# A change to a kernel

A Trainium2 kernel in raw Bass. Each change is traced through the code before it is run; then its result is given, and at the end why.

## The inputs

From the reference program:

~~~python
kernel_name = 'mk_early_fusion_d1_tok_img2048_r4_60660c'
~~~

The reference program's inputs, by name, type and shape:

~~~text
x: float32 [8, 192, 64, 2]
txt: float32 [8, 128, 512]
L0_tok_log_dt: float32 [192]
L0_tok_B_ri: float32 [192, 64, 2]
L0_tok_inv_A_real: float32 [192, 64]
L0_tok_A_imag: float32 [192, 64]
L0_attn_Wq: float32 [512, 512]
L0_attn_Wk: float32 [128, 512]
L0_attn_Wv: float32 [128, 512]
L0_attn_Wo: float32 [512, 512]
L0_attn_bo: float32 [512]
L0_ffn_w_gate: float32 [2048, 512]
L0_ffn_w_up: float32 [2048, 512]
L0_ffn_w_down: float32 [512, 2048]
~~~

## The kernel

This version passes the check below. Parts that the changes do not touch are left out, as marked.

~~~python
import math
from contextlib import ExitStack
import concourse.bass as bass
from concourse import mybir
F32 = mybir.dt.float32
BF16 = mybir.dt.bfloat16
I32 = mybir.dt.int32
ACT = mybir.ActivationFunctionType
ALU = mybir.AluOpType
AX = mybir.AxisListType
NB = 8
NH = 192
NS = 64
L = 512
TXT = 128
SEQ = NH + TXT
ROUND = 1.5 * 2.0 ** 23
# ... lines 18 to 21 left out
        self.eng, self.sem, self.n, self.base = eng, sem, 0, 0
# ... lines 23 to 28 left out
class Mem:
# ... lines 30 to 33 left out
    def ps(self, name, shape, dt=F32):
        return self.ctx.enter_context(self.nc.psum_tensor(self.phase + name, shape, dt))
    def sem(self, name):
        return self.ctx.enter_context(self.nc.semaphore(self.phase + name))
def identities(nc, P):
    m = Mem(nc)
    with m.ctx:
        s = m.sem("id_step")
        with nc.Block() as block:
            @block.gpsimd
            def _(pool):
# ... lines 45 to 49 left out
                nc.gpsimd.tensor_copy(P["identb"][:], P["ident"][:]).then_inc(s, 1)
# ... lines 51 to 59 left out
def ssm_phase(nc, I, P):
# ... lines 61 to 66 left out
    with m.ctx:
# ... lines 68 to 102 left out
        s_tx = m.sem("x_transposed")
# ... lines 104 to 129 left out
        with nc.Block() as block:
# ... lines 131 to 154 left out
            def _(pool):
                for s, step in enumerate((8, 1, 64)):
                    nc.gpsimd.iota(lvi[:, s, :], pattern=[[step, 8]], base=0, channel_multiplier=0).then_inc(s_iota, 1)
# ... lines 158 to 169 left out
            def _(dve):
                link = Chain(dve, s_dve)
                tt = nc.vector.tensor_tensor
                ts = nc.vector.tensor_scalar
# ... lines 174 to 201 left out
                tt(S(FC), S(T2), S(R1), ALU.subtract).then_inc(s_d2a, 1)
# ... lines 203 to 205 left out
                tt(t3[:], t3[:], tb[:, 0], ALU.subtract).then_inc(s_d2a, 1)
# ... lines 207 to 232 left out
                link(ts(S(GIM), S(T1), 2.0, None, ALU.mult))
                nc.vector.tensor_copy(sm[0:64, G1, :], sm[0:64, GRE, :])
                ts(sm[64:128, G1, :], sm[64:128, GIM, :], -1.0, None, ALU.mult)
                ts(sm[0:64, G2, :], sm[0:64, GIM, :], -1.0, None, ALU.mult)
                link(ts(sm[64:128, G2, :], sm[64:128, GRE, :], -1.0, None, ALU.mult))
# ... lines 238 to 244 left out
                link(tt(GA, GA, g2, ALU.add))
# ... lines 246 to 248 left out
                tt(GB, GB, g2, ALU.subtract).then_inc(s_gb, 1)
# ... lines 250 to 278 left out
            def _(act):
                A = nc.scalar.activation
                act.wait_ge(ld, 16 * 6)
                A(dt[:], dt[:], ACT.Exp).then_inc(s_a2d, 1)
                for j in range(2):
                    act.wait_ge(s_tp, j + 1)
                    nc.scalar.copy(prm[:, 2 * j:2 * j + 2, :], PS[j][:, 0:2 * NH].rearrange("p (q h) -> p q h", q=2)).then_inc(s_prm, 1)
                act.wait_ge(s_prm, 1)
                A(S(EA), prm[:, 0, :], ACT.Exp).then_inc(s_a2d, 1)
                act.wait_ge(s_zr, 2)
                for i, step in enumerate((8, 1, 64)):
                    for j in range(8):
                        A(e3[:, i, :, j], S(ZR), ACT.Exp, scale=float(step * j))
                def copy_weights(n):
# ... lines 293 to 297 left out
                    A(dst, src, ACT.Copy, scale=0.25 if name == "wqT" else 1.0).then_inc(s_ac, 1)
                act.wait_ge(s_d2a, 1)
                A(S(EX), S(ZR), ACT.Exp).then_inc(s_kc, 2)
                A(S(TH), S(ZR), ACT.Tanh, scale=0.5).then_inc(s_act, 1)
                A(S(SY), S(F1), ACT.Sin, scale=TURN)
                A(S(CY), S(FC), ACT.Sin, scale=TURN)
                A(S(SH), S(FH), ACT.Sin, scale=TURN).then_inc(s_a2d, 1)
                for n in range(5):
                    copy_weights(n)
                def sum_piece(n):
# ... lines 308 to 310 left out
                    A(junk[:], stg[:, 4 * slot(n):4 * slot(n) + 4, :].rearrange("p t l -> p (t l)"), ACT.Abs,
                      accum_out=P["acc"][:, n // 4, n % 4:n % 4 + 1]).then_inc(s_abs, 1)
                act.wait_ge(s_d2a, 2)
                A(tb[:, 1, 1:3], t3[:, 1:3], ACT.Sin, scale=TURN)
                A(tb[64:128, 0, 0], t3[64:128, 0], ACT.Sin, scale=TURN)
                A(tb[0:64, 1, 0], t3[0:64, 0], ACT.Sin, scale=-TURN).then_inc(s_act, 1)
                act.wait_ge(s_act, 2)
                A(t3[:], t3[:], ACT.Abs).then_inc(s_act, 1)
                act.wait_ge(s_act, 3)
                A(tb[:, 0, 1:3], t3[:, 1:3], ACT.Sin, scale=-TURN, bias=P["cst"][:, 2:3]).then_inc(s_a2d, 1)
                A(tb[0:64, 0, 0], t3[0:64, 0], ACT.Sin, scale=-TURN, bias=P["cst"][0:64, 2:3])
                A(tb[64:128, 1, 0], t3[64:128, 0], ACT.Sin, scale=-TURN, bias=P["cst"][64:128, 2:3]).then_inc(s_a2d, 1)
# ... lines 323 to 326 left out
                def copy_kernel(k, u):
                    act.wait_ge(s_k, k * 2 + u + 3)
                    nc.scalar.copy(KC[:, bass.ds(k * 2 * KSTEP + u * KSTEP, KSTEP), :],
# ... lines 330 to 337 left out
                for q in range(1, 16, 2):
                    act.wait_ge(s_tr, q + 1)
                    nc.scalar.copy(H0.rearrange("p t (a b) -> p b t a", a=NA)[:, 4 * q:4 * q + 4],
                                   PS[q % 8][0:HP, :].rearrange("p (b t a) -> p b t a", b=4, t=16)).then_inc(s_h0[1], 1)
            @block.tensor
            def _(pe):
                T = nc.tensor.transpose
                pe.wait_ge(ld, 16 * 6)
                for j in range(4):
# ... lines 347 to 349 left out
                    for hh in range(HH):
                        ins = T(PS[j // 2][:, (j % 2) * NH + hh * HP:(j % 2) * NH + (hh + 1) * HP],
# ... lines 352 to 355 left out
                for v in range(2):
                    for t in range(12):
                        ins = T(PS[2 + 3 * v + t // 4][:, 128 * (t % 4):128 * (t % 4) + 128],
# ... lines 359 to 361 left out
                for n in range(10):
# ... lines 363 to 368 left out
                    for c in range(4):
                        ins = T(PK[n % 2][:, 128 * c:128 * c + 128], stg[:, n, 128 * c:128 * c + 128], P["ident"][:])
# ... lines 371 to 385 left out
                for q in range(16):
                    if q >= 8:
                        pe.wait_ge(s_h0[q % 2], (q - 8) // 2 + 1)
                    for b in range(4):
                        ins = T(PS[q % 8][0:HP, 128 * b:128 * b + 128], KC[:, :, 4 * q + b], P["ident"][:])
                    ins.then_inc(s_tr, 1)
class Count:
    def __init__(self, m, name, n):
        self.sem, self.n = m.sem(name), n
    def this(self, b, k=None):
        return (b + 1) * self.n + (self.n if k is None else k)
    def last(self, b, k=None):
        return b * self.n + (self.n if k is None else k)
def give_credits(nc, counts):
    with nc.Block() as block:
        @block.vector
        def _(dve):
            for c in counts:
                dve.sem_inc(c.sem, c.n)
def attention_phase(nc, I, P, h0d, xhd, D_, h1d):
# ... lines 406 to 416 left out
    with m.ctx:
# ... lines 418 to 440 left out
        ST = [m.ps(f"ST{i}", [128, 2, 512]) for i in range(2)]
        R = m.ps("R", [128, 2, 512])
        OA = m.ps("OA", [128, 512])
        PJ = m.ps("PJ", [128, 512])
# ... lines 445 to 448 left out
        qb = [t[:].rearrange("p c t -> p (c t)").bitcast(BF16)[:, 0:2048] for t in aT]
# ... lines 450 to 475 left out
        s_q = m.sem("quantised")
        s_t = m.sem("transposed")
        s_e = m.sem("copied")
        C = lambda name, n: Count(m, name, n)
        each = lambda name, n, k=NP: [C(f"{name}{i}", n) for i in range(k)]
        c_x, c_r = C("x_loaded", 32), C("residual_loaded", 32)
        c_xp, c_xT = C("x_transposed", 4), C("x_copied", 4)
        c_pj = C("projected", 5)
        c_q1, c_r1, c_q2, c_q3 = C("part1", 5), C("rest1", 5), C("part2", 5), C("part3", 5)
        c_vp, c_v = C("values_projected", 1), C("values_copied", 1)
        c_qd = each("parts_stored", 16, NP + 1)
        c_kl, c_ql = C("key_stack_loaded", 48), each("query_stack_loaded", 48)
        c_m, c_mr = C("scores_rows", NT * NP), C("maxima", NT * NP)
        c_mt, c_nm, c_sh = C("maxima_transposed", NP), C("shifts_split", 2 * NP), each("shifts_loaded", 32)
        c_s, c_e = C("scores", 10 * NP), C("exps", 10 * NP)
        c_av, c_oe = C("values_weighted", 8), C("outputs_copied", 8)
        c_os, c_ol, c_ul = each("outputs_stored", 32, 2), each("outputs_loaded", 32, 2), each("sums_loaded", 32, 2)
        c_rc = C("sums_inverted", NP)
        c_an = C("attention_normalised", NP)
        c_wo, c_h1, c_hs = C("out_projected", 3), C("h1_ready", 3), C("h1_stored", 32)
# ... lines 496 to 499 left out
        def batches(eng, step):
            step(0, 0, lambda d: 0 <= d < NB)
            with eng.Fori(0, (NB - 4) // 2) as i:
                for u in range(2):
                    step(i * 2 + 1 + u, 1 - u, lambda d: True)
            for b in range(NB - 3, NB + 1):
                step(b, b % 2, lambda d: 0 <= b + d < NB)
        def wait_moved(eng, c, b, p, before=0):
# ... lines 508 to 511 left out
        with nc.Block() as block:
            @block.sync
            def _(sp):
                def load_x(b):
                    bb = bass.ds(b, 1)
                    wait(sp, c_xp, c_xp.last(b))
                    sp.dma_start(xb[0:96, 0:2, :], xhd[bb, 0:NH, :].rearrange("o (k p) l -> (o p) k l", p=96)).then_inc(c_x.sem, 16)
                    sp.dma_start(xb[:, 2, :], xhd[bb, NH:, :].rearrange("o p l -> (o p) l")).then_inc(c_x.sem, 16)
                def load_residual(b):
                    bb = bass.ds(b, 1)
                    wait(sp, c_hs, c_hs.last(b))
# ... lines 523 to 528 left out
                def store_parts(b, n):
                    wait(sp, c_q3, c_q3.this(b, n + 1))
                    if n == 0:
                        wait(sp, c_kl, c_kl.last(b))
                    else:
                        wait(sp, c_ql[n - 1], c_ql[n - 1].last(b))
                    sp.dma_start(D_["parts"][n].rearrange("s x t -> x s t"), qp[:, n, :, :]).then_inc(c_qd[n].sem, 16)
                def load_queries(b, p):
                    wait(sp, c_s, c_s.last(b, 10 * p + 10))
# ... lines 538 to 542 left out
                def load_keys(b, par):
                    wait(sp, c_s, c_s.last(b, 0))
# ... lines 545 to 548 left out
                def load_shifts(b, p):
                    wait(sp, c_nm, c_nm.this(b, 2 * p + 2))
                    for n, part in enumerate((n1, n2)):
                        if n:
                            wait(sp, c_an, c_an.last(b, p + 1))
# ... lines 554 to 559 left out
                def load_outputs(b, par, p, last):
                    if last:
# ... lines 562 to 566 left out
                def step(b, par, has):
                    for p in range(NP):
                        b3, par3, p3, k3 = group(b, par, p, 3)
                        b1, par1, p1, k1 = group(b, par, p, 1)
                        bo, paro, po, ko = group(b, par, p, -2)
                        if has(ko):
                            load_outputs(bo, paro, po, not has(k1))
                        if has(k1):
                            load_shifts(b1, p1)
                        if has(k3):
                            load_queries(b3, p3)
                        if p and has(1):
                            store_parts(b + 1, p + 1)
                        if p == 0 and has(1):
                            store_parts(b + 1, 0)
                        if has(-1 if p == 0 else 0):
                            store_outputs(*((b - 1, 3) if p == 0 else (b, p - 1)))
                        if p == 0 and has(1):
                            load_keys(b + 1, 1 - par)
                            store_parts(b + 1, 1)
                        if p == 0 and has(-1):
                            load_residual(b - 1)
                        if p == 2 and has(2):
                            if not has(-1):
                                sp.wait_ge(s_xo, 16 * (NB - 2))
                            load_x(b + 2)
                    if has(-1):
                        store_h1(b - 1)
# ... lines 595 to 610 left out
                batches(sp, step)
                wait(sp, c_hs, c_hs.this(NB - 1))
            @block.tensor
            def _(pe):
                mm = nc.tensor.matmul
                def rows(b, par, p, i):
# ... lines 617 to 620 left out
                    for k in range(2):
                        t = 2 * i + k
                        wait(pe, c_mr, c_mr.this(b, NT * p + t - 1))
                        mm(R[:, k, 0:SEQ], qsf[p][0:KR, 128 * t:128 * t + 128], ks[par][0:KR, 2 * p + t // 10, :], start=True, stop=True).then_inc(c_m.sem, 1)
# ... lines 625 to 628 left out
                def scores(b, par, p, unit):
# ... lines 630 to 634 left out
                    for h in range(2):
                        for gp in ((kind // 2,) if kind < 4 else (0, 1)):
# ... lines 637 to 639 left out
                            ins = mm(o, ks[par][:, g, c0:c0 + cn], qs[p][:, GRP * gp + 2 * u + h, :], start=True, stop=True)
                    ins.then_inc(c_s.sem, 1)
                def weighted(b, par, p, gp, ch, behind_shifts):
# ... lines 643 to 651 left out
                    for j in range(GRP):
                        if ch < 2:
                            mm(OA[32 * j:32 * j + 32, 0:SEQ], vt[par][:, ch, g, :], pr[p % 2][:, 2 * gp + ch, j, :], start=(ch == 0), stop=False)
                        else:
                            ins = mm(OA[32 * j:32 * j + 32, 0:SEQ], vt[par][64 * gp:64 * gp + 64, 2, g, :],
# ... lines 657 to 659 left out
                def transpose_x(b, c, has_before):
                    if c == 0:
                        wait(pe, c_x, c_x.this(b))
                        if has_before:
                            wait(pe, c_h1, c_h1.this(b - 3))
                    else:
                        wait(pe, c_xT, c_xT.this(b, c))
                    for s, (t0, tn) in enumerate(TOK):
                        ins = nc.tensor.transpose(PJ[:, t0:t0 + tn], xb[0:tn, s, 128 * c:128 * c + 128], P["ident"][0:tn, 0:tn])
                    ins.then_inc(c_xp.sem, 1)
                def project(b, n, c, has_before=False):
# ... lines 671 to 680 left out
                    ins = mm(PJ[:, 0:SEQ], w, xT[:, c, :], start=(c == 0), stop=(c == 3))
                    if c == 3:
                        ins.then_inc(c_pj.sem, 1)
                def values(b, i):
# ... lines 685 to 688 left out
                    for c in range(4):
                        ins = mm(PJ[p0:p0 + cn, 128 * ch:128 * ch + 128], xT[:, c, c0:c0 + cn], P["wvT"][:, c, :], start=(c == 0), stop=(c == 3))
                    if i == 3:
                        ins.then_inc(c_vp.sem, 1)
                def project_out(b, par, s, c, has_after):
# ... lines 694 to 701 left out
                    ins = mm(PJ[0:tn, :], aT[par][:, c, t0:t0 + tn], P["woT"][:, c, :], start=(c == 0), stop=(c == 3))
                    if c == 3:
                        ins.then_inc(c_wo.sem, 1)
                def step(b, par, has):
                    for p in range(NP):
# ... lines 707 to 710 left out
                        T = lambda c: has(1) and transpose_x(b + 1, c, has(-1))
# ... lines 712 to 715 left out
                        for unit in range(10):
# ... lines 717 to 722 left out
                            if p == 0:
                                if unit == 0:
                                    T(0)
                                elif unit == 1:
                                    W(0, 0), W(0, 1), T(1)
                                elif unit == 2:
                                    W(0, 2), T(2)
                                elif unit == 3:
                                    T(3)
# ... lines 732 to 777 left out
                def piece(n):
                    pe.wait_ge(s_q, n + 1)
                    if n >= 2:
                        pe.wait_ge(s_e, n - 1)
                    for c in range(4):
                        for t in range(4):
                            ins = nc.tensor.transpose(PT[n % 2][:, 512 * c + 128 * t:512 * c + 128 * t + 128],
                                                      qb[n % 2][:, 512 * t + 128 * c:512 * t + 128 * c + 128], P["identb"][:])
                    ins.then_inc(s_t, 1)
                pe.wait_ge(s_tot, 1)
                mm(OA[:, 0:3], ones[:], tot[:], start=True, stop=True).then_inc(s_pm, 1)
# ... lines 789 to 809 left out
                pe.wait_ge(s_e, 8)
                batches(pe, step)
            @block.scalar
            def _(act):
                def copy_x(b, c):
                    wait(act, c_xp, c_xp.this(b, c + 1))
                    nc.scalar.copy(xT[:, c, :], PJ[:, 0:SEQ]).then_inc(c_xT.sem, 1)
                def part1(b, n):
                    wait(act, c_qd[n], c_qd[n].last(b))
                    wait(act, c_pj, c_pj.this(b, n + 1))
                    nc.scalar.copy(qp[:, n, 0, :], PJ[:, 0:SEQ]).then_inc(c_q1.sem, 1)
                def part2(b, n):
                    wait(act, c_r1, c_r1.this(b, n + 1))
                    nc.scalar.copy(qp[:, n, 1, :], rr[:]).then_inc(c_q2.sem, 1)
                def values(b, par):
                    wait(act, c_vp, c_vp.this(b))
                    nc.scalar.copy(vt[par][:, :, :, 0:16], PJ[:, 0:384].rearrange("p (s g d) -> p s g d", s=3, g=KVH)).then_inc(c_v.sem, 1)
                def copy_outputs(b, p, gp):
# ... lines 828 to 830 left out
                    nc.scalar.copy(os_[p % 2][:, gp, :], OA[:, 0:SEQ]).then_inc(c_oe.sem, 1)
                def step(b, par, has):
                    for p in range(NP):
                        bw, parw, pw, kw = group(b, par, p, -1)
                        O = lambda gp: has(kw) and copy_outputs(bw, pw, gp)
                        T = lambda c: has(1) and copy_x(b + 1, c)
                        A1 = lambda n: has(1) and part1(b + 1, n)
                        A2 = lambda n: has(1) and part2(b + 1, n)
                        for unit in range(10):
                            n = 10 * p + unit
                            if has(0):
                                if unit == 0:
                                    wait(act, c_av, c_av.last(b, 6 + 2 * p) if p < 2 else c_av.this(b, 2 * (p - 1)))
# ... lines 844 to 846 left out
                            if p == 0:
                                if unit == 2:
                                    O(0)
                                if unit < 4:
                                    T(unit)
# ... lines 852 to 879 left out
                def load_piece(n):
                    if n >= SLOTS:
                        act.wait_ge(s_q, n - SLOTS + 1)
                    act.dma_start(stg[:, n % SLOTS, :].rearrange("p (i f) -> p i f", i=4), weights_piece(I, n)).then_inc(s_ld[n % SLOTS], 16)
                def round_piece(n):
                    act.wait_ge(s_ld[n % SLOTS], 16 * (n // SLOTS + 1))
                    w = n // 4
                    nc.scalar.activation(stg[:, n % SLOTS, :], stg[:, n % SLOTS, :], ACT.Identity,
                                         scale=P["inv"][:, w:w + 1], bias=P["cst"][:, 0:1]).then_inc(s_r, 1)
                def normalise_text(c):
                    nc.scalar.activation(TX[:, c, :], TX[:, c, :], ACT.Identity, scale=rs[:, c:c + 1], bias=nb[:, c:c + 1]).then_inc(s_nr, 1)
                def normalise_rows(c):
                    for k in range(2):
                        n = NB * (k + 1) + c
                        nc.scalar.activation(H0[:, NB * k + c, :], H0[:, NB * k + c, :], ACT.Identity,
                                             scale=rs[0:96, n:n + 1], bias=nb[0:96, n:n + 1]).then_inc(s_nr, 1)
# ... lines 896 to 900 left out
                for v in vt:
                    nc.scalar.activation(v[:, :, :, 16:32], P["ident"][:, 0:1].unsqueeze(2).unsqueeze(3).to_broadcast([128, 3, KVH, 16]),
                                         ACT.Copy, scale=0.0, bias=1.0)
                act.wait_ge(s_tot, 1)
                nc.scalar.activation(P["acc"][:, 0, 0:1], P["cst"][:, 2:3], ACT.Exp)
# ... lines 906 to 950 left out
                batches(act, step)
            @block.gpsimd
            def _(pool):
                tt = nc.gpsimd.tensor_tensor
                def part3(b, n):
                    wait(pool, c_q2, c_q2.this(b, n + 1))
                    tt(qp[:, n, 2, :], rr[:], qp[:, n, 1, :], ALU.subtract).then_inc(c_q3.sem, 1)
# ... lines 958 to 961 left out
                def step(b, par, has):
                    for p in range(NP):
                        bo, paro, po, ko = group(b, par, p, -2)
                        if has(1):
                            part3(b + 1, p + 1 if p else 0)
                        if p == 0 and has(1):
                            part3(b + 1, 1)
                        if has(ko):
                            normalise(bo, paro, po)
                def rstd(g):
                    pool.wait_ge(s_var, g + 1)
                    v, r = GROUPS[g](mvg[:, :, :, 1]), GROUPS[g](rsg)
                    nc.gpsimd.tensor_scalar(r, v, LN_EPS, None, ALU.add).then_inc(s_ve, 1)
# ... lines 975 to 978 left out
                rstd(0)
                rstd(1)
                part3(0, 0)
                part3(0, 1)
                rstd(2)
                for n in range(2, 5):
                    part3(0, n)
                batches(pool, step)
            @block.vector
            def _(dve):
                tt = nc.vector.tensor_tensor
                def rest1(b, n):
                    wait(dve, c_q1, c_q1.this(b, n + 1))
                    wait(dve, c_q3, c_q3.this(b, n))
                    tt(rr[:], PJ[:, 0:SEQ], qp[:, n, 0, :], ALU.subtract).then_inc(c_r1.sem, 1)
                def maximum(b, p, i):
                    if i == 0:
                        wait(dve, c_mt, c_mt.this(b, p - 1) if p >= 2 else c_mt.last(b, p + 3))
# ... lines 997 to 999 left out
                def shifts(b, p):
                    wait(dve, c_mt, c_mt.this(b, p + 1))
                    wait(dve, c_sh[(p - 2) % NP], c_sh[(p - 2) % NP].this(b) if p >= 2 else c_sh[p + 2].last(b))
# ... lines 1003 to 1005 left out
                    nc.vector.scalar_tensor_tensor(c[:], MT, -1.0, a[:], ALU.mult, ALU.subtract).then_inc(c_nm.sem, 1)
# ... lines 1007 to 1013 left out
                def add_residual(b, s):
# ... lines 1015 to 1018 left out
                    tt(ho[0:tn, s, :], PJ[0:tn, :], ho[0:tn, s, :], ALU.add).then_inc(c_h1.sem, 1)
                def step(b, par, has):
                    for p in range(NP):
                        br, parr, pr_, kr = group(b, par, p, 2)
                        bm, parm, pm, km = group(b, par, p, 1)
                        bo, paro, po, ko = group(b, par, p, -2)
                        for unit in range(10):
                            if has(kr):
                                maximum(br, pr_, unit)
                            if unit == 0 and has(km):
                                shifts(bm, pm)
                            if has(1) and (p, unit) in ((0, 6), (1, 5), (2, 5), (3, 4)):
                                rest1(b + 1, (0, 2, 3, 4)[p])
                            if unit >= 6 and has(ko):
                                invert(bo, po, unit - 6)
                            if p == 0 and unit == 9 and has(1):
                                rest1(b + 1, 1)
                            if p == 3 and unit == 7 and has(-1):
                                add_residual(b - 1, 1)
                        if p >= 2 and has(-1):
                            add_residual(b - 1, 2 * p - 4)
                def moments(t):
                    nc.vector.bn_stats(st[0:96, t, :], H0[:, t - NB, :]).then_inc(s_bn, 1)
                def aggregate(ts):
                    for t in ts:
# ... lines 1044 to 1049 left out
                def quantise(n):
                    dve.wait_ge(s_r, n + 1)
                    if n >= 2:
                        dve.wait_ge(s_t, n - 1)
                    nc.vector.tensor_scalar(qb[n % 2], stg[:, n % SLOTS, :], ROUND, 1.0, ALU.subtract, ALU.min).then_inc(s_q, 1)
                def copy_out(n):
                    dve.wait_ge(s_t, n + 1)
                    r = n % 4
                    nc.vector.tensor_scalar(P["gT" if n < 4 else "uT"][:, :, 512 * r:512 * r + 512],
                                            PT[n % 2].rearrange("p (c x) -> p c x", c=4), -1.0, None, ALU.max).then_inc(s_e, 1)
# ... lines 1060 to 1062 left out
                moments(NB)
                moments(2 * NB)
# ... lines 1065 to 1068 left out
                nc.vector.tensor_scalar(P["ws"][:], OA[:, 0:3], 1.0 / (2048 * 512), LN_EPS, ALU.mult, ALU.add).then_inc(s_ws, 1)
# ... lines 1070 to 1072 left out
                for k in range(3):
# ... lines 1074 to 1076 left out
                    ins = nc.vector.tensor_scalar(xb[0:pt, k, :], src, mv[0:pt, t, 0:1], rs[0:pt, t:t + 1], ALU.subtract, ALU.mult)
# ... lines 1078 to 1080 left out
                for t in rest[:9]:
                    moments(t)
# ... lines 1083 to 1085 left out
                for t in rest[9:]:
                    moments(t)
# ... lines 1088 to 1108 left out
                            if unit == 3:
                                quantise(5)
                            elif unit == 4:
                                copy_out(4)
                            elif unit == 6:
                                quantise(6)
                            elif unit == 7:
                                copy_out(5)
                            elif unit == 9:
                                copy_out(6)
                        elif unit == 1:
                            quantise(7)
                        elif unit == 6:
                            copy_out(7)
                batches(dve, step)
def ffn_phase(nc, I, P, h1d, out):
    NTI, HID = NB * SEQ // 128, 2048
    m = Mem(nc, "ffn_")
    with m.ctx:
        two = lambda name, shape, dt=F32: [m.sb(f"{name}{i}", shape, dt) for i in range(2)]
        ha, hf, hc = two("ha", [128, L]), two("hf", [128, L]), two("hc", [128, L])
        xq, xqT = two("xq", [128, L], BF16), two("xqT", [128, 4, 128], BF16)
        stt = two("st", [128, 6])
        sc = two("sc", [128, 16])
        sg = two("sg", [128, 512])
        hid = two("hid", [128, HID])
        hq, hqT = two("hq", [128, HID], BF16), two("hqT", [128, 16, 128], BF16)
        oo = two("oo", [128, L])
        mh = m.sb("mh", [128, 1])
        dT = m.sb("dT", [128, 16, 512], BF16)
        bo = m.sb("bo", [128, L])
        stg = P["room"][:, 0:4 * 2048].rearrange("p (r f) -> p r f", r=4)
        qb = [m.sb(f"qb{i}", [128, 2048], BF16) for i in range(2)]
        s_bo = m.sem("bias_loaded")
        s_ld = [m.sem(f"down_piece_loaded{r}") for r in range(4)]
        s_r = m.sem("down_rounded_plus")
# ... lines 1145 to 1171 stand in the diff
            with eng.Fori(0, (NTI - 4) // 2) as i:
                for u in range(2):
                    step(i * 2 + 2 + u, i + 1, u, lambda d: True)
            for t in range(NTI - 2, NTI + 2):
                step(t, t // 2, t % 2, lambda d: 0 <= t + d < NTI)
# ... lines 1177 to 1189 stand in the diff
                    if has(0):
                        if has(-2):
                            sp.wait_ge(c_o.sem, c_o.this(t - 2))
                        sp.dma_start(hf[par][:], h1d[bass.ds(t * 128, 128), :]).then_inc(cf[par].sem, 16)
                    if has(-2):
# ... lines 1195 to 1200 stand in the diff
            @block.gpsimd
            def _(pool):
                nc.gpsimd.memset(mh[:], -0.5)
                pool.wait_ge(s_bo, 16)
                def step(t, half, par, has):
                    if has(2):
                        s = lambda k: sc[par][:, k:k + 1]
                        pool.wait_ge(ca[par].sem, ca[par].this(half + 1))
                        nc.gpsimd.tensor_tensor(ha[par][:], ha[par][:], bo[:], ALU.add).then_inc(c_ab.sem, 1)
                    if has(0):
                        pool.wait_ge(cf[par].sem, cf[par].this(half))
                        nc.gpsimd.tensor_tensor(hf[par][:], hf[par][:], bo[:], ALU.add).then_inc(c_fb.sem, 1)
                    if has(2):
                        pool.wait_ge(c_ag.sem, c_ag.this(t + 2))
                        nc.gpsimd.tensor_tensor(s(VE), s(VAR), s(VE), ALU.add).then_inc(c_ve.sem, 1)
                        pool.wait_ge(c_ve.sem, c_ve.this(t + 2))
                        nc.gpsimd.tensor_tensor(s(RS), s(VE), mh[:], ALU.pow).then_inc(c_rs.sem, 1)
                        nc.gpsimd.tensor_tensor(hc[par][:], ha[par][:], s(MEAN).to_broadcast([128, L]), ALU.subtract).then_inc(c_ce.sem, 1)
                steps(pool, step)
            @block.tensor
            def _(pe):
                mm, T = nc.tensor.matmul, nc.tensor.transpose
                def gate_up(t, par, n):
                    pe.wait_ge(c_mu.sem, c_mu.this(t, n - 1) if n >= 2 else c_mu.last(t, n + 3))
                    for ps, w in ((PG, "gT"), (PU, "uT")):
# ... lines 1226 to 1291 stand in the diff
                            act.wait_ge(c_ih.sem, c_ih.this(t))
# ... lines 1293 to 1328 stand in the diff
                ts, tt, stn = nc.vector.tensor_scalar, nc.vector.tensor_tensor, nc.vector.scalar_tensor_tensor
                def moments(t, par):
                    dve.wait_ge(c_ab.sem, c_ab.this(t))
                    nc.vector.bn_stats(stt[par][:], ha[par][:]).then_inc(c_ch.sem, 1)
# ... lines 1333 to 1339 stand in the diff
                        dve.wait_ge(c_ch.sem, c_ch.this(t, k))
                    def row_steps():
                        dve.wait_ge(c_ce.sem, c_ce.this(t))
                        link(nc.vector.tensor_reduce(s(AM), hc[par][:], axis=AX.X, op=ALU.max, apply_absolute_value=True), 2)
                        dve.wait_ge(c_rs.sem, c_rs.this(t))
                        link(ts(s(SX), s(AM), s(RS), 1.0 / 127.0, ALU.mult, ALU.mult), 3)
                        link(ts(s(SX), s(SX), LN_EPS, None, ALU.add), 4)
                        link(nc.vector.reciprocal(s(IX), s(SX)), 5)
                        link(tt(s(IX), s(IX), s(RS), ALU.mult), 6)
# ... lines 1349 to 1392 stand in the diff
                        dve.wait_ge(c_hch.sem, c_hch.this(t, 1))
                        ts(s(SH), s(AM2), 1.0 / 127.0, LN_EPS, ALU.mult, ALU.add).then_inc(c_hch.sem, 1)
                        dve.wait_ge(c_hch.sem, c_hch.this(t, 2))
                        nc.vector.reciprocal(s(IH), s(SH)).then_inc(c_ih.sem, 1)
                        tt(s(SHD), s(SH), P["ws"][:, 2:3], ALU.mult)
                    if has(2):
                        moments(t + 2, par)
                steps(dve, step)
def program(nc, I, out):
    P = {}
    h0d = nc.dram_tensor("h0_scratch", (NB, NH, L), F32, kind="Internal").ap()
    xhd = nc.dram_tensor("xh_scratch", (NB, SEQ, L), F32, kind="Internal").ap()
    h1d = nc.dram_tensor("h1_scratch", (NB * SEQ, L), F32, kind="Internal").ap()
    D_ = {"parts": [nc.dram_tensor(f"parts_scratch{n}", (3, 128, SEQ), BF16, kind="Internal").ap() for n in range(5)],
          "outs": [nc.dram_tensor(f"outs_scratch{p}", (2, 128, SEQ), F32, kind="Internal").ap() for p in range(4)]}
    m = Mem(nc)
    with m.ctx:
        P["ident"] = m.sb("ident", [128, 128])
        P["identb"] = m.sb("identb", [128, 128], BF16)
        P["cst"] = m.sb("cst", [128, 3])
        P["ws"] = m.sb("ws", [128, 3])
        P["inv"] = m.sb("inv", [128, 3])
        P["acc"] = m.sb("acc", [128, 3, 4])
        P["st"] = m.sb("st", [128, 24, 6])
        P["room"] = m.sb("room", [128, (16 + NB) * L])
        P["H0"] = P["room"][0:96, 0:16 * L].rearrange("p (t l) -> p t l", l=L)
        P["TX"] = P["room"][:, 16 * L:].rearrange("p (t l) -> p t l", l=L)
        for name, n in (("wqT", 512), ("wkT", 128), ("wvT", 128), ("woT", 512)):
            P[name] = m.sb(name, [128, 4, n])
        identities(nc, P)
        ssm_phase(nc, I, P)
        P["gT"] = m.sb("gT", [128, 4, 2048], BF16)
        P["uT"] = m.sb("uT", [128, 4, 2048], BF16)
        attention_phase(nc, I, P, h0d, xhd, D_, h1d)
        ffn_phase(nc, I, P, h1d, out.rearrange("b s l -> (b s) l"))
# ... lines 1428 to 1445 left out
~~~

## The check

Each version is built for the chip and then run in the instruction-level simulator with its race detector on. The run must end, and the outputs must be finite and agree with the reference within bounds. A version can fail by a data race, a semaphore race, a deadlock, NaN or inf, wrong values, a read of memory that it has not written, or a refusal by the build. The simulator fills memory that was never written with NaN and refuses most reads of bytes that still belong to an earlier tile.

## Change 1, to the kernel above

~~~diff
--- before.py
+++ after.py
@@ -1145,27 +1145,24 @@
         s_qm = m.sem("down_clipped_above")
         s_q = m.sem("down_quantised")
         s_t = m.sem("down_transposed")
-        s_e = [m.sem("down_copied_dve"), m.sem("down_copied_act")]
         PG = [m.ps(f"PG{i}", [128, 512]) for i in range(2)]
         PU = [m.ps(f"PU{i}", [128, 512]) for i in range(2)]
-        PX = m.ps("PX", [128, 8, 128], BF16)
-        PH = [m.ps(f"PH{i}", [128, 8, 128], BF16) for i in range(2)]
-        PD = m.ps("PD", [128, 512])
+        PD = [m.ps(f"PD{i}", [128, 512]) for i in range(2)]
         MEAN, VAR, RS, AM, SX, IX, SXG, SXU, AM2, SH, IH, SHD, VE = range(13)
         C = lambda name, n: Count(m, name, n)
         ca = [C("norm_rows_loaded0", 16), C("norm_rows_loaded1", 16)]
         cf = [C("sum_rows_loaded0", 16), C("sum_rows_loaded1", 16)]
         co = [C("out_stored0", 16), C("out_stored1", 16)]
-        c_ch, c_ag, c_ve, c_rs, c_ce = C("norm_chain", 7), C("moments", 1), C("var_eps", 1), C("rstd", 1), C("centred", 1)
+        c_ch, c_ag, c_ve, c_rs, c_ce = C("norm_chain", 6), C("moments", 1), C("var_eps", 1), C("rstd", 1), C("centred", 1)
         c_ab, c_fb = C("norm_rows_biased", 1), C("sum_rows_biased", 1)
-        c_xq, c_xt, c_xe = C("x_quantised", 1), C("x_transposed", 1), C("x_copied", 1)
+        c_xr, c_xc, c_xq, c_xe = C("x_rounded_plus", 1), C("x_rounded", 1), C("x_quantised", 1), [C("x_transposed0", 16), C("x_transposed1", 16)]
         c_gu, c_si, c_mu = C("gate_up", 4), C("silu", 4), C("hidden", 4)
         c_hch, c_ih = C("hidden_chain", 2), C("hidden_scale", 1)
         c_ht1, c_ht2 = C("h_rounded_plus", 2), C("h_rounded", 2)
-        c_htp, c_hc = C("h_transposed", 2), [C("h_copied0", 1), C("h_copied1", 1)]
+        c_hc = [[C(f"h_transposed{p}{h}", 16) for h in range(2)] for p in range(2)]
         c_dn, c_o = C("down", 1), C("out_ready", 1)
-        give_credits(nc, ca + cf + co + [c_ch, c_ag, c_ve, c_rs, c_ce, c_ab, c_fb, c_xq, c_xt, c_xe, c_gu, c_si, c_mu, c_hch, c_ih,
-                                         c_ht1, c_ht2, c_htp, c_dn, c_o] + c_hc)
+        give_credits(nc, ca + cf + co + [c_ch, c_ag, c_ve, c_rs, c_ce, c_ab, c_fb, c_xr, c_xc, c_xq, c_gu, c_si, c_mu, c_hch, c_ih,
+                                         c_ht1, c_ht2, c_dn, c_o] + c_xe + c_hc[0] + c_hc[1])
         def steps(eng, step):
             for t in (-2, -1, 0, 1):
                 step(t, t // 2, t % 2, lambda d: 0 <= t + d < NTI)
@@ -1177,13 +1174,26 @@
         with nc.Block() as block:
             @block.sync
             def _(sp):
+                def transpose_x(t, half, par, reused):
+                    sp.wait_ge(c_xq.sem, c_xq.this(t))
+                    if reused:
+                        sp.wait_ge(c_gu.sem, c_gu.this(t - 2))
+                    sp.dma_start(xqT[par][:], xq[par][:], transpose=True).then_inc(c_xe[par].sem, 16)
+                def transpose_hidden(t, half, par, h, reused):
+                    if h == 0 and reused:
+                        sp.wait_ge(c_dn.sem, c_dn.this(t - 2))
+                    sp.wait_ge(c_ht2.sem, c_ht2.this(t, h + 1))
+                    sp.dma_start(hqT[par][:, 8 * h:8 * h + 8, :], hq[par][:, 1024 * h:1024 * h + 1024], transpose=True).then_inc(c_hc[par][h].sem, 16)
                 def step(t, half, par, has):
+                    prev = half if par else half - 1
                     if has(2):
                         if has(0):
                             sp.wait_ge(c_xq.sem, c_xq.this(t))
                         sp.dma_start(ha[par][:], h1d[bass.ds((t + 2) * 128, 128), :]).then_inc(ca[par].sem, 16)
                         if not has(1):
                             sp.dma_start(bo[:], I["bo"].partition_broadcast(128)).then_inc(s_bo, 16)
+                    if has(-1):
+                        transpose_hidden(t - 1, prev, 1 - par, 0, has(-3))
                     if has(1) and not has(0):
                         for r in range(4):
                             sp.dma_start(stg[:, r, :].rearrange("p (i f) -> p i f", i=4), weights_piece(I, 8 + r)).then_inc(s_ld[r], 16)
@@ -1195,6 +1205,14 @@
                         if not has(0):
                             sp.wait_ge(c_o.sem, c_o.this(t - 2))
                         sp.dma_start(out[bass.ds((t - 2) * 128, 128), :], oo[par][:]).then_inc(co[par].sem, 16)
+                    if has(0) and not has(-1):
+                        for r in range(4):
+                            sp.wait_ge(s_q, r + 1)
+                            sp.dma_start(dT[:, :, 128 * r:128 * r + 128], qb[r % 2][:], transpose=True).then_inc(s_t, 16)
+                    if has(1):
+                        transpose_x(t + 1, half + par, 1 - par, has(-1))
+                    if has(-1):
+                        transpose_hidden(t - 1, prev, 1 - par, 1, has(-3))
                 steps(sp, step)
                 for c in co:
                     sp.wait_ge(c.sem, c.this(NTI // 2 - 1))
@@ -1226,66 +1244,33 @@
                         for c in range(4):
                             ins = mm(ps[n % 2][:], xqT[par][:, c, :], P[w][:, c, 512 * n:512 * n + 512], start=(c == 0), stop=(c == 3))
                     ins.then_inc(c_gu.sem, 1)
-                def transpose_hidden(t, par, h):
-                    pe.wait_ge(c_ht2.sem, c_ht2.this(t, h + 1))
-                    pe.wait_ge(c_hc[h].sem, c_hc[h].last(t))
-                    for c in range(8):
-                        k = 8 * h + c
-                        ins = T(PH[h][:, c, :], hq[par][:, 128 * k:128 * k + 128], P["identb"][:])
-                    ins.then_inc(c_htp.sem, 1)
+                def down(t, half, par, h, reused=False):
+                    pe.wait_ge(c_hc[par][h].sem, c_hc[par][h].this(half))
+                    if h == 0 and reused:
+                        pe.wait_ge(c_o.sem, c_o.this(t - 2))
+                    for k in range(8 * h, 8 * h + 8):
+                        ins = mm(PD[par][:], hqT[par][:, k, :], dT[:, k, :], start=(k == 0), stop=(k == 15))
+                    if h == 1:
+                        ins.then_inc(c_dn.sem, 1)
                 def step(t, half, par, has):
-                    if has(-1) and not has(-2):
-                        for e in s_e:
-                            pe.wait_ge(e, 4)
+                    prev = half if par else half - 1
                     if has(0):
-                        pe.wait_ge(c_xe.sem, c_xe.this(t))
+                        pe.wait_ge(c_xe[par].sem, c_xe[par].this(half))
                         gate_up(t, par, 0)
                     if has(-2):
-                        down(t - 2, par, 1)
+                        down(t - 2, half - 1, par, 1)
                     if has(0):
-                        for n in (1, 2):
+                        for n in (1, 2, 3):
                             gate_up(t, par, n)
-                            if not has(-1):
-                                down_piece(n - 1)
                     if has(-1):
-                        transpose_hidden(t - 1, 1 - par, 0)
-                    if has(0):
-                        gate_up(t, par, 3)
-                        if not has(-1):
-                            down_piece(2)
-                    if has(1):
-                        pe.wait_ge(c_xq.sem, c_xq.this(t + 1))
-                        pe.wait_ge(c_xe.sem, c_xe.this(t))
-                        for c in range(4):
-                            ins = T(PX[:, c, :], xq[1 - par][:, 128 * c:128 * c + 128], P["identb"][:])
-                        ins.then_inc(c_xt.sem, 1)
-                    if has(0) and not has(-1):
-                        down_piece(3)
-                    if has(-1):
-                        down(t - 1, 1 - par, 0)
-                        transpose_hidden(t - 1, 1 - par, 1)
-                def down(t, par, h):
-                    pe.wait_ge(c_hc[h].sem, c_hc[h].this(t))
-                    if h == 0:
-                        pe.wait_ge(c_o.sem, c_o.this(t - 1))
-                    for k in range(8 * h, 8 * h + 8):
-                        ins = mm(PD[:], hqT[par][:, k, :], dT[:, k, :], start=(k == 0), stop=(k == 15))
-                    if h == 1:
-                        ins.then_inc(c_dn.sem, 1)
-                def down_piece(r):
-                    pe.wait_ge(s_q, r + 1)
-                    for h in range(2):
-                        if r:
-                            pe.wait_ge(s_e[h], r)
-                        for c in range(8):
-                            k = 8 * h + c
-                            ins = T(PH[h][:, c, :], qb[r % 2][:, 128 * k:128 * k + 128], P["identb"][:])
-                        ins.then_inc(s_t, 1)
+                        if not has(-2):
+                            pe.wait_ge(s_t, 64)
+                        down(t - 1, prev, 1 - par, 0, has(-3))
                 steps(pe, step)
             @block.scalar
             def _(act):
                 A = nc.scalar.activation
-                def round_hidden(t, par, k):
+                def round_hidden(t, half, par, k):
                     h = slice(1024 * (k // 2), 1024 * (k // 2) + 1024)
                     if k % 2 == 0:
                         if k == 0:
@@ -1293,36 +1278,30 @@
                         A(hid[par][:, h], hid[par][:, h], ACT.Identity, scale=sc[par][:, IH:IH + 1], bias=P["cst"][:, 0:1]).then_inc(c_ht1.sem, 1)
                     else:
                         act.wait_ge(c_ht1.sem, c_ht1.this(t, k // 2 + 1))
+                        act.wait_ge(c_hc[par][k // 2].sem, c_hc[par][k // 2].last(half))
                         A(hq[par][:, h], hid[par][:, h], ACT.Identity, bias=P["cst"][:, 1:2]).then_inc(c_ht2.sem, 1)
-                def copy_hidden(t, par, h):
-                    act.wait_ge(c_htp.sem, c_htp.this(t, h + 1))
-                    nc.scalar.copy(hqT[par][:, 8 * h:8 * h + 8, :], PH[h][:]).then_inc(c_hc[h].sem, 1)
+                def round_x(t, par):
+                    act.wait_ge(c_ch.sem, c_ch.this(t, 6))
+                    A(hc[par][:], hc[par][:], ACT.Identity, scale=sc[par][:, IX:IX + 1], bias=P["cst"][:, 0:1]).then_inc(c_xr.sem, 1)
                 def step(t, half, par, has):
-                    if has(-2):
-                        copy_hidden(t - 2, par, 1)
+                    if has(1) and not has(0):
+                        round_x(t + 1, 1 - par)
+                        for r in range(3):
+                            round_down(r)
                     for n in range(4):
                         if has(-1):
-                            if n == 3:
-                                copy_hidden(t - 1, 1 - par, 0)
                             for k in ((0,), (1, 2), (3,), ())[n]:
-                                round_hidden(t - 1, 1 - par, k)
+                                round_hidden(t - 1, half if par else half - 1, 1 - par, k)
                         if has(0):
                             act.wait_ge(c_gu.sem, c_gu.this(t, n + 1))
                             A(sg[n % 2][:], PG[n % 2][:], ACT.Silu, scale=sc[par][:, SXG:SXG + 1]).then_inc(c_si.sem, 1)
-                            if n and not has(-1):
-                                copy_down(n - 1)
+                            if n == 1 and has(1):
+                                round_x(t + 1, 1 - par)
                             if n == 1 and not has(-1):
                                 round_down(3)
-                    if has(0) and not has(-1):
-                        copy_down(3)
                 def round_down(r):
                     act.wait_ge(s_ld[r], 16)
                     A(stg[:, r, :], stg[:, r, :], ACT.Identity, scale=P["inv"][:, 2:3], bias=P["cst"][:, 0:1]).then_inc(s_r, 1)
-                def copy_down(r):
-                    act.wait_ge(s_t, 2 * r + 2)
-                    nc.scalar.copy(dT[:, 8:16, 128 * r:128 * r + 128], PH[1][:]).then_inc(s_e[1], 1)
-                for r in range(3):
-                    round_down(r)
                 steps(act, step)
             @block.vector
             def _(dve):
@@ -1333,7 +1312,7 @@
                     dve.wait_ge(c_ch.sem, c_ch.this(t, 1))
                     nc.vector.memset(sc[par][:, VE:VE + 1], LN_EPS)
                     nc.vector.bn_aggr(sc[par][:, MEAN:VAR + 1], stt[par][:]).then_inc(c_ag.sem, 1)
-                def normalise_steps(t, par):
+                def normalise_steps(t, half, par):
                     s = lambda k: sc[par][:, k:k + 1]
                     def link(ins, k):
                         ins.then_inc(c_ch.sem, 1)
@@ -1349,44 +1328,37 @@
                     def rounding():
                         tt(s(SXG), s(SX), P["ws"][:, 0:1], ALU.mult)
                         tt(s(SXU), s(SX), P["ws"][:, 1:2], ALU.mult)
-                        link(ts(hc[par][:], hc[par][:], s(IX), ROUND, ALU.mult, ALU.add), 7)
-                        ts(xq[par][:], hc[par][:], ROUND, 127.0, ALU.subtract, ALU.min).then_inc(c_xq.sem, 1)
+                        dve.wait_ge(c_xr.sem, c_xr.this(t))
+                        dve.wait_ge(c_xe[par].sem, c_xe[par].last(half))
+                        ts(xq[par][:], hc[par][:], ROUND, 127.0, ALU.subtract, ALU.min).then_inc(c_xc.sem, 1)
+                        dve.wait_ge(c_xc.sem, c_xc.this(t))
+                        ts(xq[par][:], xq[par][:], -128.0, None, ALU.max).then_inc(c_xq.sem, 1)
                     return row_steps, rounding
                 def quantise_down(r):
                     dve.wait_ge(s_r, r + 1)
                     if r >= 2:
-                        dve.wait_ge(s_t, 2 * r - 2)
+                        dve.wait_ge(s_t, 16 * r - 16)
                     ts(qb[r % 2][:], stg[:, r, :], ROUND, 1.0, ALU.subtract, ALU.min).then_inc(s_qm, 1)
                     dve.wait_ge(s_qm, r + 1)
                     ts(qb[r % 2][:], qb[r % 2][:], -1.0, None, ALU.max).then_inc(s_q, 1)
-                def copy_down(r):
-                    dve.wait_ge(s_t, 2 * r + 1)
-                    nc.vector.tensor_copy(dT[:, 0:8, 128 * r:128 * r + 128], PH[0][:]).then_inc(s_e[0], 1)
                 def step(t, half, par, has):
                     s = lambda k: sc[par][:, k:k + 1]
-                    row_steps, rounding = normalise_steps(t + 1, 1 - par) if has(1) else (None, None)
+                    row_steps, rounding = normalise_steps(t + 1, half + par, 1 - par) if has(1) else (None, None)
                     for n in range(4):
-                        if has(1) and n == 3:
-                            dve.wait_ge(c_xt.sem, c_xt.this(t + 1))
-                            ts(xqT[1 - par][:], PX[:, 0:4, :], -128.0, None, ALU.max).then_inc(c_xe.sem, 1)
                         if has(0):
                             dve.wait_ge(c_si.sem, c_si.this(t, n + 1))
                             stn(hid[par][:, 512 * n:512 * n + 512], PU[n % 2][:], s(SXU), sg[n % 2][:], ALU.mult, ALU.mult).then_inc(c_mu.sem, 1)
                             if not has(-1):
                                 quantise_down(n)
-                                if n:
-                                    copy_down(n - 1)
                         if has(1) and n == 0:
                             row_steps()
-                        if has(1) and n == 1:
+                        if has(1) and n == 2:
                             rounding()
                         if has(-2) and n == 1:
                             dve.wait_ge(c_dn.sem, c_dn.this(t - 2))
                             dve.wait_ge(c_fb.sem, c_fb.this(t - 2))
                             dve.wait_ge(co[par].sem, co[par].last(half - 1))
-                            stn(oo[par][:], PD[:], s(SHD), hf[par][:], ALU.mult, ALU.add).then_inc(c_o.sem, 1)
-                    if has(0) and not has(-1):
-                        copy_down(3)
+                            stn(oo[par][:], PD[par][:], s(SHD), hf[par][:], ALU.mult, ALU.add).then_inc(c_o.sem, 1)
                     if has(0):
                         dve.wait_ge(c_mu.sem, c_mu.this(t))
                         nc.vector.tensor_reduce(s(AM2), hid[par][:], axis=AX.X, op=ALU.max, apply_absolute_value=True).then_inc(c_hch.sem, 1)
~~~

### Trace

1. The diff, hunk by hunk.
   - Declarations: `s_e`, `PX` and `PH` go, `PD` becomes two tiles, `c_ch` drops to 6. `c_xr`, `c_xc`, per-parity `c_xe` and per-parity, per-half `c_hc` (16 each) appear, and the credits follow.
   - SP: `transpose_x`, `transpose_hidden` and four weight transposes qb -> dT that raise `s_t` by 16 each.
   - PE: transposes are removed. `down` uses `PD[par]`, and a wait `s_t >= 64` is added.
   - ACT: copies are removed. `round_x` (in place on hc) is new, and `round_down` 0..2 moves into step -1.
   - DVE: x is clipped in two ops on xq, PSUM copies are removed, `quantise_down` waits `s_t >= 16*r-16`, and rounding moves to n == 2.

2. PSUM: PG 2 + PU 2 + PD 2 is six fp32 [128,512] tiles, one 2 KiB bank each, so 6 of 8 banks. SBUF has no new tile. The removed names `PX`, `PH`, `s_e`, `c_htp` and `c_xt` have no reader left in the printed lines.

3. Are the DMA transposes legal operands? They are issued from `nc.sync` (HWDGE), bf16, 128 partitions, SBUF to SBUF. The Trainium skill on DMA engines requires a 2-byte dtype, a partition count that is a multiple of 16, an SBUF destination and 32-byte alignment. The dT slice starts at 256*r bytes with a row step of 1024 bytes, and the hqT slice at 2048*h bytes, so alignment holds. Blocks go [128, 128*c + x] -> [x, c, 128], and element counts match (512, 1024, 2048 per partition). How the builder handles a three-dimensional destination is not shown. All the transposes stand on one issuing stream, SP, so the two-stream corruption does not arise.

4. Credits and counts. `c_ch`: `bn_stats` gives 1 and links 2 to 6 give five more, total 6, which is what `round_x` waits for. Each `c_xe[par]` gets a 16 credit; tile 0 (half 0) lifts it to 32 and `this(0)` = 32. `c_hc[par][h]` goes the same way. `last(0)` = 16 is met by the credit. The counts agree.

5. First trips, looking for a cycle. At t=-1, DVE does `row_steps(0)`, ACT does `round_x(0)`, and DVE at n == 2 clips and raises `c_xq`. SP, after issuing the four weight loads, runs `transpose_x(0, 0, 0)`. At t=0, PE `gate_up(0)` waits for `c_xe[0]` = 32. ACT silu follows, DVE quantises r = 0..3 along n, SP issues weight transposes as `s_q` climbs, and then `transpose_x(1)`. DVE's n == 2 rounding of tile 1 needs `c_xr(1)`, which ACT raises after silu n = 1, itself after `row_steps(1)` at n == 0. No cycle here.

6. A middle trip t. SP first needs `c_ht2(t-1,1)`: ACT n=1, after silu(t,0), needing `c_xe(t)` from SP step t-1. SP's hf load needs `c_o(t-2)`: DVE n=1 after `c_dn(t-2)`, from PE `down(t-2, .., 1)` right after `gate_up(t,0)`, needing the last transpose of SP step t-1. SP's `transpose_x(t+1)` needs DVE n=2. SP's last needs `c_ht2(t-1,2)`, ACT n=2. PE `down(t-1,..,0)` needs SP's first transpose of this step. All of these point backward, and the tail drops x work without leaving a wait. In the first Fori trip, t=2 with `has(-3)` true, `c_dn.this(-1)` equals n, the credit, so it passes.

7. Buffer reuse in the steady loop. xq is rewritten after `c_xe[par].last(half)`, where `half + par` is the half of tile t+1. xqT is overwritten after `c_gu.this(t-2)`. hq is rewritten after `c_hc[par][k//2].last(half)`. hqT is overwritten after `c_dn` of two tiles earlier. `PD[par]` is started again after `c_o.this(t-2)`. Pool rewrites hc only after `c_ag` of the next tile of that parity, which follows DVE's `c_xc` wait. Where these semaphores are per parity (`c_xe`, `c_hc`), the next increment on each comes only after its consumers have moved on. For `c_xe[par]`, `transpose_x(t+2)` needs `c_gu.this(t)`, and PE reaches `gate_up(t)` only after waiting on `c_xe(t)`.

8. Now `s_t`, the one semaphore of the new DMA transposes that is not split. SP runs, for r = 0..3, `sp.wait_ge(s_q, r + 1)` and then a transpose `.then_inc(s_t, 16)`. Nothing between two of them waits for the earlier one to finish. DVE runs `dve.wait_ge(s_t, 16 * r - 16)` for r = 2 (16) and r = 3 (32) before overwriting `qb[r % 2]`.

9. Question: can DMA 1 be in flight when DVE waits for 16? DMA 1 needs only `s_q >= 2`, raised by `quantise_down(1)`, which has no `s_t` wait because of `if r >= 2`. DVE reaches r=2 after mu(0,2), rows that depend on gate and silu, not on `s_t`. So DMA 0 (from qb[0]) and DMA 1 (from qb[1]) may be in flight together, both raising `s_t`. The value 16 can be reached by, say, ten increments of DMA 0 and six of DMA 1. The same holds at r=3: 32 can be met with DMA 2's increments, since DMA 2 needs only `s_q >= 3`, raised before that wait.

10. Does issuing from one queue order them? The Trainium skill's DMA page says completion is not FIFO per issuing engine, that participating engines finish independently, and that two in-flight DMAs sharing a semaphore can satisfy a wait meant for the earlier one; it asks for one semaphore per in-flight slot. So the wait does not prove that qb[0] has been read, and the overwrite at r=2 is unordered with it. In the old code `s_t` was raised by PE matmuls, which complete in program order, so intermediate values were sound there. The conversion to DMA carried the shared semaphore over.

11. PE's `s_t >= 64` is the full total of four DMAs, so it is sound. The weight loads keep `s_ld[r]`, one per slot.

12. Weighing: no cycle, PSUM fits, and steady-state reuse is guarded. The fault is the intermediate wait on `s_t`, reached in step 0 of the ffn phase in every run, since the program never orders the DMAs among themselves. A check for waits that different increments can meet should report it; the data race on `qb` is its consequence. The residual doubt is whether the builder accepts the transposes' shapes, and whether the checker treats one queue's DMAs as ordered. Forecast: a semaphore race.

Verdict before the run: it fails with a semaphore race (chance of passing: 20 in 100).

### Result

The version failed with a semaphore race.

~~~text
SemaphoreRace: DVE (I-10096) waits for semaphore $207 ffn_down_transposed >= 16, which can be met by SP (I-9222) (incremented it to 16) and also by SP (I-9224) (incremented it to 32): on hardware the wait may pass after either.
~~~

## Trying a fix

Steps 8 to 10 found it: $207 `ffn_down_transposed` is `s_t`, and DVE's wait for 16 at r = 2 can count either of the two SP transposes in the message. A repair can supply one semaphore per `qb` slot; PE then needs 32 on each.

~~~diff
--- before.py
+++ after.py
@@ -1145,5 +1145,5 @@
         s_qm = m.sem("down_clipped_above")
         s_q = m.sem("down_quantised")
-        s_t = m.sem("down_transposed")
+        s_t = [m.sem(f"down_transposed{i}") for i in range(2)]
         PG = [m.ps(f"PG{i}", [128, 512]) for i in range(2)]
         PU = [m.ps(f"PU{i}", [128, 512]) for i in range(2)]
@@ -1209,5 +1209,5 @@
                         for r in range(4):
                             sp.wait_ge(s_q, r + 1)
-                            sp.dma_start(dT[:, :, 128 * r:128 * r + 128], qb[r % 2][:], transpose=True).then_inc(s_t, 16)
+                            sp.dma_start(dT[:, :, 128 * r:128 * r + 128], qb[r % 2][:], transpose=True).then_inc(s_t[r % 2], 16)
                     if has(1):
                         transpose_x(t + 1, half + par, 1 - par, has(-1))
@@ -1265,5 +1265,6 @@
                     if has(-1):
                         if not has(-2):
-                            pe.wait_ge(s_t, 64)
+                            for e in s_t:
+                                pe.wait_ge(e, 32)
                         down(t - 1, prev, 1 - par, 0, has(-3))
                 steps(pe, step)
@@ -1338,5 +1339,5 @@
                     dve.wait_ge(s_r, r + 1)
                     if r >= 2:
-                        dve.wait_ge(s_t, 16 * r - 16)
+                        dve.wait_ge(s_t[r % 2], 16)
                     ts(qb[r % 2][:], stg[:, r, :], ROUND, 1.0, ALU.subtract, ALU.min).then_inc(s_qm, 1)
                     dve.wait_ge(s_qm, r + 1)
~~~

Transpose r + 2 on a slot's semaphore needs `s_q >= r + 3`, which DVE raises only after its wait for 16 on that semaphore. So the wait can count only transpose r, and PE's 32 and 32 are full totals. The patch adds one semaphore and no new dependency cycle. The remaining risk is a fault hidden behind the early stop, such as the layout of a transposed block or a reuse in the steady loop; the printed waits appear to cover the latter. Chance of passing: 83 in 100.

The patched version passed the check.

The pass confirms that one semaphore per `qb` slot, with 16 for DVE and 32 twice for PE, clears the message and that no other fault stood behind it in this check; the patched version was not run on a chip. The patch cures the fault: transposes 0 and 1 may still be in flight together, and nothing of the change is given up. The printed lines show no other place to mend.

## Why change 1 failed

The deciding rule is in the message, and the Trainium skill's DMA page agrees: the up to 16 engines of a DMA finish independently, so two in-flight DMAs sharing a semaphore can satisfy a wait meant for the earlier one. In the kernel before the change PE transposes raised `s_t`, and these complete in program order.

By that rule a chip can be harmed: DVE may overwrite `qb[0]` while transpose 0 still reads it (not run).

The trace in hindsight. The forecast before the run was right, and steps 8 to 10 decided it. Step 3 left open whether the builder takes the transposes' three-dimensional destinations; the patched version keeps them and passes, which settles that for the build. Step 12's doubt, whether one queue's DMAs count as ordered, is settled by the message as far as this wait goes: the completion of an earlier DMA is not taken as ordered before that of a later one. Step 9's second case, 32 at r = 3, is not in the message; the patch covers it too. The data race on `qb` that step 12 calls a consequence is not in the message; in the patched version the overwrite of `qb` stays, but behind a wait that only the right transpose can meet.

To carry over. When work on an in-order engine is moved to DMAs, list every wait on an intermediate value of its old semaphore and check that every later DMA on it is ordered after that wait, or after the completion of the DMAs that the wait counts; otherwise give each in-flight slot its own semaphore, and make the same check on each.
